# A change to a kernel

A Trainium2 kernel in raw Bass. Each change is traced through the code before it is run; then its result is given, and at the end why.

## The reference

~~~python
import numpy as np
import jax
import jax.numpy as jnp
def _softmax(x, axis=-1):
    return jax.nn.softmax(x, axis=axis)
def _gelu(x):
    return jax.nn.gelu(x, approximate=True)
def _silu(x):
    return jax.nn.silu(x)
def _sigmoid(x):
    return jax.nn.sigmoid(x)
def _layernorm(x, axis=-1, eps=1e-05):
    m = jnp.mean(x, axis=axis, keepdims=True)
    v = jnp.var(x, axis=axis, keepdims=True)
    return (x - m) / jnp.sqrt(v + eps)
def _scatter_add(tgt, idx, src, axis=0):
    return tgt.at[idx].add(src)
def _segment_sum(src, seg, n):
    return jax.ops.segment_sum(src, seg, n)
kernel_name = 'mk_seq_postln_d1_jaxref_r4_f3a9bd'
def setup_inputs(seed: int=0):
    np.random.seed(seed)
    _w = jnp.asarray
    def _L0_attn_setup():
        import jax, jax.numpy as jnp
        import numpy as np
        B, L, D = (2, 512, 256)
        H = 16
        DH = D // H
        def rope_tables(seq_len, dim):
            inv_freq = 1.0 / 10000.0 ** (jnp.arange(0, dim, 2, dtype=jnp.float32) / dim)
            t = jnp.arange(seq_len, dtype=jnp.float32)
            freqs = jnp.outer(t, inv_freq)
            emb = jnp.concatenate([freqs, freqs], -1)
            return (jnp.cos(emb), jnp.sin(emb))
        def rotate_half(x):
            x1, x2 = (x[..., :x.shape[-1] // 2], x[..., x.shape[-1] // 2:])
            return jnp.concatenate([-x2, x1], axis=-1)
        key = jax.random.key(seed)
        k1, k2, k3 = jax.random.split(key, 3)
        x = jax.random.normal(k1, (B, L, D), dtype=jnp.float32)
        Wqkv = jax.random.normal(k2, (D, 3 * D), dtype=jnp.float32) / np.sqrt(D)
        Wo = jax.random.normal(k3, (D, D), dtype=jnp.float32) / np.sqrt(D)
        return {'x': x, 'Wqkv': Wqkv, 'Wo': Wo}
    _L0_attn_in = _L0_attn_setup()
    def _L0_ffn_setup():
        import jax, jax.numpy as jnp
        import numpy as np
        D, H, O, E, TOPK = (256, 1024, 256, 8, 2)
        B, S = (4, 256)
        key = jax.random.key(seed)
        ks = jax.random.split(key, 12)
        std = 0.02
        return {'hidden_states': jax.random.normal(ks[0], (B, S, D), dtype=jnp.float32), 'norm_weight': jnp.ones((D,), dtype=jnp.float32), 'router_w': jax.random.normal(ks[1], (E, D), dtype=jnp.float32) * std, 'sw1': jax.random.normal(ks[2], (D, H), dtype=jnp.float32) * (1.0 / np.sqrt(D)), 'sb1': jnp.zeros((H,), dtype=jnp.float32), 'sw2': jax.random.normal(ks[3], (H, O), dtype=jnp.float32) * (1.0 / np.sqrt(H)), 'sb2': jnp.zeros((O,), dtype=jnp.float32), 'ew1': jax.random.normal(ks[4], (E, D, H), dtype=jnp.float32) * (1.0 / np.sqrt(D)), 'eb1': jnp.zeros((E, H), dtype=jnp.float32), 'ew2': jax.random.normal(ks[5], (E, H, O), dtype=jnp.float32) * (1.0 / np.sqrt(H)), 'eb2': jnp.zeros((E, O), dtype=jnp.float32)}
    _L0_ffn_in = _L0_ffn_setup()
    _d = {'L0_attn_x': _L0_attn_in['x'], 'L0_attn_Wqkv': _L0_attn_in['Wqkv'], 'L0_attn_Wo': _L0_attn_in['Wo'], 'L0_ffn_norm_weight': _L0_ffn_in['norm_weight'], 'L0_ffn_router_w': _L0_ffn_in['router_w'], 'L0_ffn_sw1': _L0_ffn_in['sw1'], 'L0_ffn_sb1': _L0_ffn_in['sb1'], 'L0_ffn_sw2': _L0_ffn_in['sw2'], 'L0_ffn_sb2': _L0_ffn_in['sb2'], 'L0_ffn_ew1': _L0_ffn_in['ew1'], 'L0_ffn_eb1': _L0_ffn_in['eb1'], 'L0_ffn_ew2': _L0_ffn_in['ew2'], 'L0_ffn_eb2': _L0_ffn_in['eb2']}
    _x0 = _d['L0_attn_x']
    _d['L0_attn_x'] = jax.random.normal(jax.random.fold_in(jax.random.key(seed), 1), (8, 512, 256), dtype=_x0.dtype)
    del _x0
    return _d
def reference(L0_attn_x, L0_attn_Wqkv, L0_attn_Wo, L0_ffn_norm_weight, L0_ffn_router_w, L0_ffn_sw1, L0_ffn_sb1, L0_ffn_sw2, L0_ffn_sb2, L0_ffn_ew1, L0_ffn_eb1, L0_ffn_ew2, L0_ffn_eb2):
    def _L0_attn_ref(x, Wqkv, Wo):
        import jax, jax.numpy as jnp
        import numpy as np
        B, L, D = (2, 512, 256)
        H = 16
        DH = D // H
        def rope_tables(seq_len, dim):
            inv_freq = 1.0 / 10000.0 ** (jnp.arange(0, dim, 2, dtype=jnp.float32) / dim)
            t = jnp.arange(seq_len, dtype=jnp.float32)
            freqs = jnp.outer(t, inv_freq)
            emb = jnp.concatenate([freqs, freqs], -1)
            return (jnp.cos(emb), jnp.sin(emb))
        def rotate_half(x):
            x1, x2 = (x[..., :x.shape[-1] // 2], x[..., x.shape[-1] // 2:])
            return jnp.concatenate([-x2, x1], axis=-1)
        b, l, d = x.shape
        qkv = (x @ Wqkv).reshape(b, l, 3, H, DH)
        q, k, v = (qkv[:, :, 0], qkv[:, :, 1], qkv[:, :, 2])
        cos, sin = rope_tables(l, DH)
        cos = cos[:, None, :]
        sin = sin[:, None, :]
        q = q * cos + rotate_half(q) * sin
        k = k * cos + rotate_half(k) * sin
        scale = DH ** (-0.5)
        scores = jnp.einsum('bqhd,bkhd->bhqk', q, k) * scale
        attn = jax.nn.softmax(scores, axis=-1)
        out = jnp.einsum('bhqk,bkhd->bqhd', attn, v)
        out = out.reshape(b, l, d)
        return out @ Wo
    def _L0_ffn_ref(hidden_states, norm_weight, router_w, sw1, sb1, sw2, sb2, ew1, eb1, ew2, eb2):
        import jax, jax.numpy as jnp
        import numpy as np
        D, H, O, E, TOPK = (256, 1024, 256, 8, 2)
        B, S = (4, 256)
        b, s, d = hidden_states.shape
        var = jnp.mean(jnp.square(hidden_states), axis=-1, keepdims=True)
        normed = hidden_states * jax.lax.rsqrt(var + 1e-08) * norm_weight
        shared = jnp.maximum(normed @ sw1 + sb1, 0.0) @ sw2 + sb2
        flat = normed.reshape(-1, d)
        T = flat.shape[0]
        probs = jax.nn.sigmoid(flat @ router_w.T)
        scores, idx = jax.lax.top_k(probs, TOPK)
        w = scores / (jnp.sum(scores, axis=-1, keepdims=True) + 1e-06)
        comb = jnp.zeros((T, E), dtype=flat.dtype)
        comb = comb.at[jnp.arange(T)[:, None], idx].add(w)
        h = jnp.maximum(jnp.einsum('td,edh->teh', flat, ew1) + eb1[None, :, :], 0.0)
        eo = jnp.einsum('teh,eho->teo', h, ew2) + eb2[None, :, :]
        routed = jnp.einsum('teo,te->to', eo, comb)
        return shared + routed.reshape(b, s, -1)
    x = L0_attn_x
    x = _layernorm(x + _L0_attn_ref(x, L0_attn_Wqkv, L0_attn_Wo), axis=-1)
    x = _layernorm(x + _L0_ffn_ref(x, L0_ffn_norm_weight, L0_ffn_router_w, L0_ffn_sw1, L0_ffn_sb1, L0_ffn_sw2, L0_ffn_sb2, L0_ffn_ew1, L0_ffn_eb1, L0_ffn_ew2, L0_ffn_eb2), axis=-1)
    return x
_drawn_inputs = setup_inputs
def setup_inputs(seed=0):
    import zlib
    import numpy as np
    out = dict(_drawn_inputs(seed))
    spreads = {'L0_ffn_norm_weight': (1.0, 0.2),
     'L0_ffn_sb1': (0.0, 0.1),
     'L0_ffn_sb2': (0.0, 0.1),
     'L0_ffn_eb1': (0.0, 0.1),
     'L0_ffn_eb2': (0.0, 0.1)}
    factors = {}
    for name, (base, spread) in spreads.items():
        noise = np.random.default_rng([zlib.crc32(name.encode()), seed]).standard_normal(out[name].shape)
        drawn = base * np.exp(spread * noise) if base else spread * noise
        out[name] = jnp.asarray(drawn.astype(out[name].dtype))
    for name, factor in factors.items():
        out[name] = (out[name] * factor).astype(out[name].dtype)
    return out
~~~

## The kernel

This version passes the check below. Parts that the changes do not touch are left out, as marked.

~~~python
from contextlib import ExitStack
import concourse.bass as bass
from concourse import mybir
import numpy as np
F32 = mybir.dt.float32
F32R = mybir.dt.float32r
BF16 = mybir.dt.bfloat16
U32 = mybir.dt.uint32
I32 = mybir.dt.int32
ALU = mybir.AluOpType
ACT = mybir.ActivationFunctionType
AX_X = mybir.AxisListType.X
P = 128
class Steps:
    def __init__(self, nc, ctx, tag):
        self.nc, self.ctx, self.tag = nc, ctx, tag
    def sb(self, name, shape, dt):
        return self.ctx.enter_context(self.nc.sbuf_tensor(f"{self.tag}_{name}", shape, dt))
    def ps(self, name, shape, dt):
        return self.ctx.enter_context(self.nc.psum_tensor(f"{self.tag}_{name}", shape, dt))
    def sem(self, name):
        return self.ctx.enter_context(self.nc.semaphore(f"{self.tag}_{name}"))
def attention(nc, xT, Wqkv, rope_cos, rope_sin, attn_out, slots_x):
    D, T = xT.shape
    DH, L = rope_cos.shape[2], P * rope_cos.shape[1]
    H = D // DH
    B = T // L
    NT = L // P
    DC = D // P
# ... lines 30 to 52 left out
    with ExitStack() as ctx:
# ... lines 54 to 60 left out
        xh = a.sb("xh", [P, 2, DC, L], F32R)
        xl = a.sb("xl", [P, 2, DC, L], F32R)
        zero = a.sb("zero", [P, 2048], F32)
        ident = a.sb("ident", [P, P], BF16)
# ... lines 65 to 86 left out
        s_w = a.sem("w_loaded")
# ... lines 88 to 121 left out
        def wait(eng, it, s, v, per_group):
            if it is None and v <= 0:
                return
            assert v > 0, (v, s)
            eng.wait_ge(s, at(it, v, per_group))
        def groups(eng, period, after_loop=None):
# ... lines 128 to 142 left out
        block = ctx.enter_context(nc.Block())
# ... lines 144 to 363 left out
        def _(dve):
            LINKS = 4
            done = [0]
            def link(ins):
                ins.then_inc(s_dve, 1)
                done[0] += 1
# ... lines 370 to 441 left out
            dve.wait_ge(s_w, 48)
# ... lines 443 to 460 left out
                        for k in range(4):
                            split_max(p + 1, k, it)
# ... lines 463 to 474 stand in the diff
        rw = a.sb("rw", [P, DC, E], F32)
        nw = a.sb("nw", [P, D], F32)
        ident = a.sb("ident", [P, P], F32)
        eps = a.sb("eps", [P, 2], F32)
        at = a.sb("at", [P, 2, NT, D], F32)
# ... lines 480 to 482 left out
        sq = a.sb("sq", [P, D], F32)
        st = a.sb("st", [P, 4, 6], F32)
# ... lines 485 to 495 stand in the diff
        s_tcp = a.sem("attn_copied")
        s_prj = a.sem("projected")
        s_y = a.sem("residual_added")
        s_var = a.sem("variance")
        s_sd = a.sem("deviation")
# ... lines 501 to 503 left out
        s_row = a.sem("normed")
# ... lines 505 to 509 left out
        block = ctx.enter_context(nc.Block())
        @block.sync
        def _(sp):
            sp.dma_start(wo[:, :, :], Wo.rearrange("(c p) n -> p c n", p=P)).then_inc(s_w, 16)
            sp.dma_start(rw[:, :, :], router_wT.rearrange("(c p) e -> p c e", p=P)).then_inc(s_w, 16)
            sp.dma_start(nw[:, :], norm_w.partition_broadcast(P)).then_inc(s_w, 16)
            a_blk = attn.rearrange("(b t p) d -> b p t d", t=NT, p=P)
            x_blk = x.rearrange("(b t p) d -> b p t d", t=NT, p=P)
            for b in range(NB):
                if b >= 2:
# ... lines 520 to 525 stand in the diff
                lambda: pool.memset(ident[:, :], 0.0),
                lambda: pool.affine_select(out=ident[:, :], in_=ident[:, :], compare_op=ALU.not_equal, fill=1.0,
                                           base=0, pattern=[[-1, P]], channel_multiplier=1),
                lambda: pool.memset(eps[:, 0:1], 1e-5),
                lambda: pool.memset(eps[:, 1:2], 1e-8),
# ... lines 531 to 536 stand in the diff
        @block.tensor
        def _(pe):
            pe.wait_ge(s_id, 2)
            pe.wait_ge(s_w, 48)
            for slot in range(SLOTS):
                turn, proj, norm, route = stages(slot, (0, 1, 5, 6))
                if turn is not None:
# ... lines 544 to 549 left out
                    for c in range(DC):
                        ins = pe.transpose(psT[i % 2][:, c * P:(c + 1) * P], at[:, b % 2, t, c * P:(c + 1) * P], ident[:, :])
                    ins.then_inc(s_ttr, 1)
                if proj is not None:
# ... lines 554 to 557 left out
                    for c in range(DC):
                        ins = pe.matmul(psP[i % 2][:, 0:D], aT[:, i % 2, c * P:(c + 1) * P], wo[:, c, :],
                                        start=(c == 0), stop=(c == DC - 1))
                    ins.then_inc(s_prj, 1)
                if norm is not None:
                    i = norm
                    pe.wait_ge(s_row, i + 1)
# ... lines 565 to 571 stand in the diff
                    pe.wait_ge(s_ncp, i + 1)
                    if i >= 2:
                        pe.wait_ge(s_lcp, i - 1)
                    for c in range(DC):
                        ins = pe.matmul(psL[i % 2][:, 0:E], m.rowsT[:, c, i * P:(i + 1) * P], rw[:, c, :],
                                        start=(c == 0), stop=(c == DC - 1))
                    ins.then_inc(s_log, 1)
        @block.scalar
        def _(act):
            act.wait_ge(s_id, 4)
            for slot in range(SLOTS):
                turn, dev, rms, norm, route = stages(slot, (0, 2, 3, 5, 6))
                if turn is not None:
                    i = turn
                    act.wait_ge(s_ttr, i + 1)
# ... lines 587 to 592 stand in the diff
                    act.activation(sd[:, i % 4, 0:1], mv[:, i % 4, 1:2], ACT.Sqrt, bias=eps[:, 0:1]).then_inc(s_sd, 1)
                if rms is not None:
                    i = rms
                    act.wait_ge(s_x1, i + 1)
                    act.activation(sq[:, :], m.acc[:, i, :], ACT.Square, accum_out=ms[:, i % 4, :]).then_inc(s_ms, 1)
                    act.wait_ge(s_ms, i + 1)
                    act.activation(sd[:, i % 4, 2:3], ms[:, i % 4, :], ACT.Sqrt, bias=eps[:, 1:2], scale=1.0 / D).then_inc(s_rms, 1)
                if norm is not None:
                    i = norm
                    act.wait_ge(s_ntr, i + 1)
                    act.activation(m.rowsT[:, :, i * P:(i + 1) * P], psN[i % 2][:, 0:D].rearrange("p (c q) -> p c q", c=DC),
                                   ACT.Copy).then_inc(s_ncp, 1)
                if route is not None:
                    i = route
                    act.wait_ge(s_log, i + 1)
                    act.activation(m.logits[:, i, :], psL[i % 2][:, 0:E], ACT.Copy).then_inc(s_lcp, 1)
        @block.vector
        def _(dve):
            done = [0]
            def link(ins):
                ins.then_inc(s_dve, 1)
                done[0] += 1
                dve.wait_ge(s_dve, done[0])
            dve.wait_ge(s_w, 48)
            for slot in range(SLOTS):
                proj, dev, rms = stages(slot, (1, 3, 4))
                if dev is not None:
                    i = dev
                    dve.wait_ge(s_sd, i + 1)
                    link(dve.reciprocal(sd[:, i % 4, 1:2], sd[:, i % 4, 0:1]))
                    dve.tensor_scalar(m.acc[:, i, :], y[:, i % 4, :], mv[:, i % 4, 0:1], sd[:, i % 4, 1:2],
                                      ALU.subtract, ALU.mult).then_inc(s_x1, 1)
                if rms is not None:
# ... lines 626 to 632 stand in the diff
                    b, t = i // NT, i % NT
                    if t == 0:
                        dve.wait_ge(s_in[b % 2], 32 * (b // 2 + 1))
                    dve.wait_ge(s_prj, i + 1)
                    dve.tensor_tensor(y[:, i % 4, :], psP[i % 2][:, 0:D], xr[:, b % 2, t, :], ALU.add).then_inc(s_y, 1)
# ... lines 638 to 660 stand in the diff
        prb = a.sb("prb", [P, TILES, E], F32)
        key = a.sb("key", [P, TILES, E], F32)
        oh = a.sb("oh", [P, 2, TILES, E], F32)
        both = a.sb("both", [P, TILES, E], F32)
        top = a.sb("top", [P, 2, TILES], F32)
        kt = a.sb("kt", [P, TILES], F32)
        den = a.sb("den", [P, TILES], F32)
        tot = a.sb("tot", [P, E, TILES], F32)
        cum = a.sb("cum", [P, E, TILES], F32)
# ... lines 670 to 672 left out
        base = a.sb("base", [P, E], F32)
        pos = a.sb("pos", [P, TILES, E], F32)
# ... lines 675 to 695 stand in the diff
        rev = mk[:, 0:E]
        thr = mk[:, E:E + MOST]
        idx = mk[:, E + MOST:E + MOST + NL]
        first = mk[:, E + MOST + NL:E + MOST + NL + TILES]
        assert marks.shape[1] == E + MOST + NL + TILES
        block = ctx.enter_context(nc.Block())
        @block.sync
# ... lines 703 to 752 stand in the diff
            def link(ins):
                ins.then_inc(s_dve, 1)
                done[0] += 1
                dve.wait_ge(s_dve, done[0])
            def over_experts(v):
                return v.unsqueeze(2).to_broadcast([P, TILES, E])
# ... lines 759 to 766 left out
            def choose():
# ... lines 768 to 774 left out
                dve.tensor_tensor(both[:, :, :], oh[:, 0, :, :], oh[:, 1, :, :], ALU.add).then_inc(s_both, 1)
# ... lines 776 to 779 left out
            def place():
# ... lines 781 to 793 left out
                link(dve.tensor_tensor(pos[:, :, :], pos[:, :, :], over_tiles(base[:, :]), ALU.add))
                for k in range(2):
                    link(dve.tensor_tensor(key[:, :, :], pos[:, :, :], oh[:, k, :, :], ALU.mult))
                    link(dve.reduce_sum(spot[:, k, :], key[:, :, :], AX_X))
                dve.tensor_copy(m.slot[:, :, :], spot[:, :, :]).then_inc(s_slot, 1)
                link(dve.tensor_tensor(past[:, :, :], idx.unsqueeze(2).to_broadcast([P, NL, E]),
                                       cb[:, :].unsqueeze(1).to_broadcast([P, NL, E]), ALU.is_ge))
# ... lines 801 to 829 stand in the diff
    DC, HC = D // P, HID // P
    LT = m.list_tile
    NL = m.tile_expert.shape[1]
    RT = LT // P
    WP = 4
    HP = HC // WP
    assert NL % 2 == 0 and RT * D == 512 and RT == 2
    with ExitStack() as ctx:
        a = Steps(nc, ctx, "exp")
        ident = a.sb("ident", [P, P], F32)
        w1 = a.sb("w1", [P, 2, DC, HID], F32)
        w2 = a.sb("w2", [P, 2, HC, D], F32)
        b1 = a.sb("b1", [P, 2, HC], F32)
        b2 = a.sb("b2", [P, 2, D], F32)
# ... lines 844 to 848 left out
        xh = a.sb("xh", [P, 2, DC, LT], F32R)
        xl = a.sb("xl", [P, 2, DC, LT], F32R)
        h32 = a.sb("h32", [P, 4, LT], F32)
        hh = a.sb("hh", [P, HC, LT], F32R)
        hl = a.sb("hl", [P, HC, LT], F32R)
        ys = a.sb("ys", [P, 2, RT, D], F32)
        psT = a.ps("psT", [P, 512], F32)
        psU = [a.ps(f"psU{i}", [P, 512], F32) for i in range(4)]
        psD = [a.ps(f"psD{i}", [P, 512], F32) for i in range(RT)]
# ... lines 858 to 862 left out
        s_xh, s_xl = a.sem("rows_hi"), a.sem("rows_lo")
        s_w1h, s_w1l = a.sem("w1_hi"), a.sem("w1_lo")
        s_w2h, s_w2l = a.sem("w2_hi"), a.sem("w2_lo")
        s_up = a.sem("up")
        s_rel = a.sem("relu")
        s_hh, s_hl = a.sem("hidden_hi"), a.sem("hidden_lo")
        s_dn = a.sem("down")
        s_y = a.sem("outputs")
        s_st = [a.sem(f"stored{i}") for i in range(2)]
# ... lines 872 to 877 left out
        class Tile:
            def __init__(self, k, it, base=0):
                self.k, self.it, self.base = k, it, base
                self.j = k + 2 * base if it is None else k + 2 * base + it * 2
                self.first = it is None and base == 0
            def wait(self, eng, s, per_tile, off):
                v = per_tile * (self.k + 2 * self.base) + off
                if self.it is None:
                    if v > 0:
                        eng.wait_ge(s, v)
                else:
                    assert v + 2 * per_tile > 0
                    eng.wait_ge(s, v + self.it * (2 * per_tile))
# ... lines 891 to 897 left out
        def run(eng, tile, peel_last):
            for k in range(2):
                tile(Tile(k, None))
            with eng.Fori(1, NL // 2 - (1 if peel_last else 0)) as it:
                for k in range(2):
                    tile(Tile(k, it))
            if peel_last:
                for k in range(2):
                    tile(Tile(k, None, NL // 2 - 1))
# ... lines 907 to 912 left out
        block = ctx.enter_context(nc.Block())
        @block.sync
        def _(sp):
            def tile(t):
                k, j = t.k, t.j
                e = sp.value_load(m.tile_expert[0:1, bass.ds(j, 1)], min_val=0, max_val=E - 1)
                t.wait(sp, s_tr, 1, -1)
                sp.dma_start(xs[:, k], x_tile[bass.ds(j, 1)].rearrange("o p r d -> p (o r) d")).then_inc(s_x[k], 16)
                t.wait(sp, s_w1l, WP, -WP)
                sp.dma_start(w1[:, k], ew1[bass.ds(e, 1)].rearrange("o (c p) h -> p (o c) h", p=P)).then_inc(s_w1[k], 16)
                t.wait(sp, s_rel, HC, -HC)
                sp.dma_start(b1[:, k, :], eb1c[bass.ds(e, 1)].rearrange("o p h -> p (o h)")).then_inc(s_w1[k], 16)
                t.wait(sp, s_w2l, WP, -WP)
                sp.dma_start(w2[:, k], ew2[bass.ds(e, 1)].rearrange("o (c p) d -> p (o c) d", p=P)).then_inc(s_w2[k], 16)
                t.wait(sp, s_y, RT, -RT)
                sp.dma_start(b2[:, k, :], eb2[bass.ds(e, 1), :].to_broadcast([P, D])).then_inc(s_w2[k], 16)
            run(sp, tile, False)
        @block.gpsimd
        def _(pool):
            pool.memset(ident[:, :], 0.0).then_inc(s_id, 1)
            pool.wait_ge(s_id, 1)
            pool.affine_select(out=ident[:, :], in_=ident[:, :], compare_op=ALU.not_equal, fill=1.0,
                               base=0, pattern=[[-1, P]], channel_multiplier=1).then_inc(s_id, 1)
            def store(k, j):
                pool.dma_start(y_tile[bass.ds(j, 1)].rearrange("o p r d -> p (o r) d"), ys[:, k]).then_inc(s_st[k], 16)
            def tile(t):
                for q in range(WP):
                    t.wait(pool, s_w2h, WP, q + 1)
                    pool.tensor_tensor(w2_piece(w2l, q), w2_piece(w2[:, t.k], q), w2_piece(w2h, q).bitcast(F32),
                                       ALU.subtract).then_inc(s_w2l, 1)
                t.wait(pool, s_y, RT, RT)
                store(t.k, t.j)
            run(pool, tile, False)
            for k in range(2):
                pool.wait_ge(s_st[k], 16 * (NL // 2))
        @block.tensor
        def _(pe):
# ... lines 950 to 957 left out
            def tile(t):
                k = t.k
                t.wait(pe, s_xl, 1, 1)
                for h in range(HC):
# ... lines 962 to 965 left out
                    for c in range(DC):
                        pe.matmul(ps, w1h[:, c, cols], xh[:, k, c, :], start=(c == 0), stop=False)
                        pe.matmul(ps, w1h[:, c, cols], xl[:, k, c, :], start=False, stop=False)
                        ins = pe.matmul(ps, w1l[:, c, cols], xh[:, k, c, :], start=False, stop=(c == DC - 1))
# ... lines 970 to 972 left out
                for r in range(RT):
                    t.wait(pe, s_y, RT, r - 1)
                    for h in range(HC):
# ... lines 976 to 979 left out
                        ps, rows = psD[r][:, 0:D], slice(r * P, (r + 1) * P)
                        pe.matmul(ps, hh[:, h, rows], w2h[:, h, :], start=(h == 0), stop=False)
                        pe.matmul(ps, hh[:, h, rows], w2l[:, h, :], start=False, stop=False)
                        ins = pe.matmul(ps, hl[:, h, rows], w2h[:, h, :], start=False, stop=(h == HC - 1))
# ... lines 984 to 987 left out
        def _(act):
            def rows_hi(t):
                t.wait(act, s_tr, 1, 1)
                t.wait(act, s_up, HC, -HC)
                act.activation(xh[:, t.k], psT[:, :].rearrange("p (c r) -> p c r", c=DC), ACT.Copy).then_inc(s_xh, 1)
# ... lines 993 to 1002 left out
            def relu(t, h):
                t.wait(act, s_up, HC, h + 1)
                t.wait(act, s_hl, HC, h - 3)
                act.activation(h32[:, h % 4, :], psU[h % 4][:, 0:LT], ACT.Relu, bias=b1[:, t.k, h:h + 1]).then_inc(s_rel, 1)
# ... lines 1007 to 1020 left out
        def _(dve):
            def rows_lo(t):
                t.wait(dve, s_xh, 1, 1)
                dve.tensor_tensor(xl[:, t.k], psT[:, :].rearrange("p (c r) -> p c r", c=DC), xh[:, t.k].bitcast(F32),
                                  ALU.subtract).then_inc(s_xl, 1)
            def w1_lo(t, q):
                t.wait(dve, s_w1h, WP, q + 1)
                dve.tensor_tensor(w1_piece(w1l, q), w1_piece(w1[:, t.k], q), w1_piece(w1h, q).bitcast(F32),
                                  ALU.subtract).then_inc(s_w1l, 1)
            def split_hidden(t, h):
                t.wait(dve, s_rel, HC, h + 1)
                dve.tensor_copy(hh[:, h, :], h32[:, h % 4, :]).then_inc(s_hh, 1)
            def split_hidden_lo(t, h):
                t.wait(dve, s_hh, HC, h + 1)
                dve.tensor_tensor(hl[:, h, :], h32[:, h % 4, :], hh[:, h, :].bitcast(F32), ALU.subtract).then_inc(s_hl, 1)
            def output(t, r):
                if r == 0:
                    t.wait_pair(dve, s_w2, 32, 32)
                    t.wait_pair(dve, s_st, 16, 0)
                t.wait(dve, s_dn, RT, r + 1)
                dve.tensor_tensor(ys[:, t.k, r, :], psD[r][:, 0:D], b2[:, t.k, :], ALU.add).then_inc(s_y, 1)
# ... lines 1042 to 1054 left out
            rows_lo(Tile(0, None))
            for q in range(WP):
                w1_lo(Tile(0, None), q)
            run(dve, tile, True)
def combine(nc, slots_y, out, m):
# ... lines 1060 to 1065 stand in the diff
        y = a.sb("y", [P, R, D], F32)
# ... lines 1067 to 1078 stand in the diff
        s_dve = a.sem("vector_chain")
        block = ctx.enter_context(nc.Block())
        @block.gpsimd
        def _(pool):
            for i in range(TILES):
                if i >= R:
                    pool.wait_ge(s_y, i - R + 1)
                for k in range(2):
                    pool.indirect_dma_start(g[:, i % R, k, :], None, slots_y,
                                            bass.IndirectOffsetOnAxis(ap=m.slot[:, k, i:i + 1], axis=0)).then_inc(s_g[i % R], 16)
        @block.vector
        def _(dve):
            done = [0]
            def link(ins):
                ins.then_inc(s_dve, 1)
# ... lines 1094 to 1103 stand in the diff
                    link(dve.bn_stats(st[:, r, :], y[:, r, :]))
                    dve.bn_aggr(mv[:, r, :], st[:, r, :]).then_inc(s_var, 1)
                if i >= 1:
                    j = i - 1
# ... lines 1108 to 1122 stand in the diff
                sp.wait_ge(s_o, i + 1)
                sp.dma_start(out[i * P:(i + 1) * P, :], o[:, i % R, :]).then_inc(s_st[i % R], 16)
# ... lines 1125 to 1138 stand in the diff
        self.tile_expert = a.sb("tile_expert", [P, lists], I32)
def layer(nc, x, xT, Wqkv, rope_cos, rope_sin, Wo, norm_w, router_wT, sw1, sb1c, sw2, sb2,
          ew1, eb1c, ew2, eb2, tri, marks, out):
    T, D = x.shape
    E = ew1.shape[0]
    LT = 256
    slots = 2 * T + E * LT
    attn = nc.dram_tensor("attn_rows", (T, D), F32, kind="Internal").ap()
    slots_x = nc.dram_tensor("slots_x", (slots, D), F32, kind="Internal").ap()
# ... lines 1148 to 1156 stand in the diff
           L0_ffn_sw2, L0_ffn_sb2, L0_ffn_ew1, L0_ffn_eb1, L0_ffn_ew2, L0_ffn_eb2):
    import concourse.bacc as bacc
    from concourse.bass_utils import run_bass_kernel_spmd
    x = np.asarray(L0_attn_x)
    B, L, D = x.shape
    T = B * L
    x2 = np.ascontiguousarray(x.reshape(T, D))
    E, _, HID = L0_ffn_ew1.shape
    DH, LT = 16, 256
# ... lines 1166 to 1171 left out
    tri = np.triu(np.ones((P, P), np.float32), 1)
    lists = 2 * T // LT + E
    marks = np.concatenate([
        np.arange(E, 0, -1), LT * np.arange(T // LT), np.arange(lists), np.arange(T // P) > 0,
    ]).astype(np.float32)
    marks = np.ascontiguousarray(np.broadcast_to(marks, (P, marks.size)))
# ... lines 1178 to 1203 left out
~~~

## The check

Each version is built for the chip and then run in the instruction-level simulator with its race detector on. The run must end, and the outputs must be finite and agree with the reference within bounds. A version can fail by a data race, a semaphore race, a deadlock, NaN or inf, wrong values, a read of memory that it has not written, or a refusal by the build. The simulator fills memory that was never written with NaN and refuses most reads of bytes that still belong to an earlier tile.

## Change 1, to the kernel above

~~~diff
--- before.py
+++ after.py
@@ -463,12 +463,15 @@
             def after_loop():
                 done[0] += LINKS * BODY * (PASSES - 1)
             groups(dve, period, after_loop)
-def norm_and_route(nc, x, attn, Wo, norm_w, router_wT, m):
+EARLY_BLOCKS = 10
+def norm_and_route(nc, x, attn, Wo, norm_w, router_wT, sw1, sb1c, sw2, sb2, rows, m):
     T, D = x.shape
     DC, NT = D // P, 4
     E = router_wT.shape[1]
     NB = T // (NT * P)
     TILES = NB * NT
+    SWP = DC * sw1.shape[1] // 512
+    SPLIT_FROM = 6
     with ExitStack() as ctx:
         a = Steps(nc, ctx, "nrm")
         wo = a.sb("wo", [P, DC, D], F32)
@@ -485,11 +488,15 @@
         mv = a.sb("mv", [P, 4, 2], F32)
         sd = a.sb("sd", [P, 4, 4], F32)
         ms = a.sb("ms", [P, 4, 1], F32)
+        sw = [a.sb(f"sw{i}", [P, SWP, 512], F32) for i in range(2)]
         psT = [a.ps(f"psT{i}", [P, 512], F32) for i in range(2)]
         psP = [a.ps(f"psP{i}", [P, 512], F32) for i in range(2)]
         psN = [a.ps(f"psN{i}", [P, 512], F32) for i in range(2)]
         psL = [a.ps(f"psL{i}", [P, 512], F32) for i in range(2)]
         s_w = a.sem("weights")
+        s_sw = a.sem("shared_weights")
+        s_swh, s_swl = a.sem("shared_hi"), a.sem("shared_lo")
+        s_b2 = a.sem("bias_added")
         s_in = [a.sem(f"rows_loaded{i}") for i in range(2)]
         s_id = a.sem("identity")
         s_ttr = a.sem("attn_turned")
@@ -520,6 +527,13 @@
                     sp.wait_ge(s_y, NT * (b - 1))
                 sp.dma_start(at[:, b % 2], a_blk[b]).then_inc(s_in[b % 2], 16)
                 sp.dma_start(xr[:, b % 2], x_blk[b]).then_inc(s_in[b % 2], 16)
+                if b == 1:
+                    for w, src in ((sw[0], sw1), (sw[1], sw2)):
+                        n = src.shape[1]
+                        sp.dma_start(w[:, :, :].rearrange("p a b -> p (a b)").rearrange("p (c n) -> p c n", n=n),
+                                     src.rearrange("(c p) n -> p c n", p=P)).then_inc(s_sw, 16)
+                    sp.dma_start(m.sb1[:, :], sb1c).then_inc(s_sw, 16)
+                    sp.dma_start(m.sb2[:, :], sb2.partition_broadcast(P)).then_inc(s_sw, 16)
         @block.gpsimd
         def _(pool):
             for k, step in enumerate((
@@ -531,6 +545,17 @@
             )):
                 step().then_inc(s_id, 1)
                 pool.wait_ge(s_id, k + 1)
+            pool.wait_ge(s_sw, 64)
+            for i in range(TILES):
+                pool.wait_ge(s_row, i + 1)
+                pool.tensor_tensor(m.acc[:, i, :], m.acc[:, i, :], m.sb2[:, :], ALU.add).then_inc(s_b2, 1)
+                if SPLIT_FROM - 5 <= i < SPLIT_FROM - 5 + 4 * SWP and (i - SPLIT_FROM + 5) % 2 == 0:
+                    q = (i - SPLIT_FROM + 5) // 2
+                    pool.wait_ge(s_swh, q + 1)
+                    pool.tensor_tensor(m.sw_lo[q // SWP][:, q % SWP, :], sw[q // SWP][:, q % SWP, :],
+                                       m.sw_hi[q // SWP][:, q % SWP, :].bitcast(F32), ALU.subtract).then_inc(s_swl, 1)
+            pool.wait_ge(s_b2, TILES)
+            pool.wait_ge(s_swl, 2 * SWP)
         SLOTS = TILES + 7
         def stages(slot, lags):
             return [slot - lag if 0 <= slot - lag < TILES else None for lag in lags]
@@ -565,7 +590,7 @@
                     if i >= 2:
                         pe.wait_ge(s_ncp, i - 1)
                     for c in range(DC):
-                        ins = pe.transpose(psN[i % 2][:, c * P:(c + 1) * P], m.rows[:, i, c * P:(c + 1) * P], ident[:, :])
+                        ins = pe.transpose(psN[i % 2][:, c * P:(c + 1) * P], rows[:, i, c * P:(c + 1) * P], ident[:, :])
                     ins.then_inc(s_ntr, 1)
                 if route is not None:
                     i = route
@@ -587,6 +612,10 @@
                     if i >= 2:
                         act.wait_ge(s_prj, i - 1)
                     act.activation(aT[:, i % 2, :], psT[i % 2][:, 0:D], ACT.Copy).then_inc(s_tcp, 1)
+                if SPLIT_FROM <= slot < SPLIT_FROM + 4 * SWP and (slot - SPLIT_FROM) % 2 == 0:
+                    q = (slot - SPLIT_FROM) // 2
+                    act.wait_ge(s_sw, 64)
+                    act.activation(m.sw_hi[q // SWP][:, q % SWP, :], sw[q // SWP][:, q % SWP, :], ACT.Copy).then_inc(s_swh, 1)
                 if dev is not None:
                     i = dev
                     act.wait_ge(s_var, i + 1)
@@ -626,7 +655,7 @@
                     i = rms
                     dve.wait_ge(s_rms, i + 1)
                     link(dve.reciprocal(sd[:, i % 4, 3:4], sd[:, i % 4, 2:3]))
-                    dve.scalar_tensor_tensor(m.rows[:, i, :], m.acc[:, i, :], sd[:, i % 4, 3:4], nw[:, :],
+                    dve.scalar_tensor_tensor(rows[:, i, :], m.acc[:, i, :], sd[:, i % 4, 3:4], nw[:, :],
                                              ALU.mult, ALU.mult).then_inc(s_row, 1)
                 if proj is not None:
                     i = proj
@@ -638,23 +667,100 @@
                     dve.wait_ge(s_y, i + 1)
                     link(dve.bn_stats(st[:, i % 4, :], y[:, i % 4, :]))
                     dve.bn_aggr(mv[:, i % 4, :], st[:, i % 4, :]).then_inc(s_var, 1)
-def shared_and_dispatch(nc, sw1, sb1c, sw2, sb2, tri, marks, slots_x, m):
-    D, HID = sw1.shape
-    DC, HC = D // P, HID // P
+class Nth:
+    def __init__(self, k, it=None, base=0):
+        self.k, self.it, self.base = k, it, base
+        self.parity = k % 2
+        self.n = k if it is None else k + it * 2
+    def is_number(self, n):
+        return self.it is None and self.k == n
+    def next(self):
+        return Nth(self.k + 1, self.it)
+    def before(self):
+        return Nth(self.k - 1, self.it)
+    def wait(self, eng, s, per, off):
+        v = per * self.k + off
+        if self.it is None:
+            if v > 0:
+                eng.wait_ge(s, v)
+        else:
+            assert v + 2 * per > 0
+            eng.wait_ge(s, v + self.it * (2 * per))
+class Shared:
+    def __init__(self, a, m, first):
+        self.m, self.first = m, first
+        self.DC, self.D = m.rowsT.shape[1], m.acc.shape[2]
+        self.HC = m.sb1.shape[1]
+        self.BL = 2 * P
+        self.xh = a.sb("xh", [P, 2, self.DC, self.BL], F32R)
+        self.xl = a.sb("xl", [P, 2, self.DC, self.BL], F32R)
+        self.h32 = a.sb("h32", [P, 4, self.BL], F32)
+        self.hh = a.sb("hh", [P, self.HC, self.BL], F32R)
+        self.hl = a.sb("hl", [P, self.HC, self.BL], F32R)
+        self.psU = [a.ps(f"psU{i}", [P, 512], F32) for i in range(4)]
+        self.psD = [a.ps(f"psD{i}", [P, 2, self.D], F32) for i in range(2)]
+        self.rows_hi_ready, self.rows_lo_ready = a.sem("rows_hi"), a.sem("rows_lo")
+        self.up_done = a.sem("up")
+        self.hi_ready, self.lo_ready = a.sem("hidden_hi"), a.sem("hidden_lo")
+        self.down_done = a.sem("down")
+        self.added = a.sem("added")
+    def rows_of(self, n):
+        return self.m.rowsT[:, :, bass.ds(n.n * self.BL + self.first * P, self.BL)]
+    def rows_hi(self, act, n):
+        n.wait(act, self.up_done, self.HC, -self.HC)
+        act.activation(self.xh[:, n.parity], self.rows_of(n), ACT.Copy).then_inc(self.rows_hi_ready, 1)
+    def rows_lo(self, dve, n):
+        n.wait(dve, self.rows_hi_ready, 1, 1)
+        dve.tensor_tensor(self.xl[:, n.parity], self.rows_of(n), self.xh[:, n.parity].bitcast(F32),
+                          ALU.subtract).then_inc(self.rows_lo_ready, 1)
+    def up(self, pe, n):
+        hi, lo, x = self.m.sw1_hi, self.m.sw1_lo, n.parity
+        n.wait(pe, self.rows_lo_ready, 1, 1)
+        for h in range(self.HC):
+            n.wait(pe, self.hi_ready, self.HC, h - 3)
+            ps, cols = self.psU[h % 4][:, 0:self.BL], slice(h * P, (h + 1) * P)
+            for c in range(self.DC):
+                pe.matmul(ps, hi[:, c, cols], self.xh[:, x, c, :], start=(c == 0), stop=False)
+                pe.matmul(ps, hi[:, c, cols], self.xl[:, x, c, :], start=False, stop=False)
+                ins = pe.matmul(ps, lo[:, c, cols], self.xh[:, x, c, :], start=False, stop=(c == self.DC - 1))
+            ins.then_inc(self.up_done, 1)
+    def relu(self, act, n, h):
+        n.wait(act, self.up_done, self.HC, h + 1)
+        n.wait(act, self.lo_ready, self.HC, h - 3)
+        src = self.psU[h % 4][:, 0:self.BL]
+        act.activation(self.h32[:, h % 4, :], src, ACT.Relu, bias=self.m.sb1[:, h:h + 1])
+        act.activation(self.hh[:, h, :], src, ACT.Relu, bias=self.m.sb1[:, h:h + 1]).then_inc(self.hi_ready, 1)
+    def hidden_lo(self, eng, n, h):
+        n.wait(eng, self.hi_ready, self.HC, h + 1)
+        eng.tensor_tensor(self.hl[:, h, :], self.h32[:, h % 4, :], self.hh[:, h, :].bitcast(F32),
+                          ALU.subtract).then_inc(self.lo_ready, 1)
+    def down(self, pe, n):
+        hi, lo = self.m.sw2_hi, self.m.sw2_lo
+        n.wait(pe, self.added, 1, -1)
+        for r in range(2):
+            rows = slice(r * P, (r + 1) * P)
+            for h in range(self.HC):
+                if r == 0:
+                    n.wait(pe, self.lo_ready, self.HC, h + 1)
+                ps = self.psD[n.parity][:, r, :]
+                pe.matmul(ps, self.hh[:, h, rows], hi[:, h, :], start=(h == 0), stop=False)
+                pe.matmul(ps, self.hh[:, h, rows], lo[:, h, :], start=False, stop=False)
+                ins = pe.matmul(ps, self.hl[:, h, rows], hi[:, h, :], start=False, stop=(h == self.HC - 1))
+        ins.then_inc(self.down_done, 1)
+    def add(self, dve, n):
+        n.wait(dve, self.down_done, 1, 1)
+        acc = self.m.acc[:, bass.ds(n.n * 2 + self.first, 2), :]
+        dve.tensor_tensor(acc, self.psD[n.parity][:, :, :], acc, ALU.add).then_inc(self.added, 1)
+def shared_and_dispatch(nc, tri, marks, slots_x, rows, m):
     TILES, E = m.logits.shape[1], m.logits.shape[2]
-    BL = 512
-    NB = TILES * P // BL
-    NT = BL // P
+    NB = m.early_blocks
+    RANK_AFTER = 1
+    POOLED = 2
     LT = m.list_tile
     NL = m.tile_expert.shape[1]
     MOST = TILES * P // LT
     with ExitStack() as ctx:
         a = Steps(nc, ctx, "shr")
-        w1 = a.sb("w1", [P, DC, HID], F32)
-        w2 = a.sb("w2", [P, HC, D], F32)
-        b1 = a.sb("b1", [P, HC], F32)
-        b2 = a.sb("b2", [P, D], F32)
-        hT = a.sb("hT", [P, 2, HC, BL], F32)
         trs = a.sb("trs", [P, P], F32)
         ones = a.sb("ones", [P, P], F32)
         mk = a.sb("mk", [P, marks.shape[1]], F32)
@@ -675,21 +781,13 @@
         spot = a.sb("spot", [P, 2, TILES], F32)
         past = a.sb("past", [P, NL, E], F32)
         tef = a.sb("tef", [P, NL], F32)
-        psU = [a.ps(f"psU{i}", [P, BL], F32) for i in range(4)]
-        psD = [a.ps(f"psD{i}", [P, 512], F32) for i in range(2)]
+        shared = Shared(a, m, 0)
         psR = a.ps("psR", [P, 512], F32)
         psC = a.ps("psC", [P, 512], F32)
-        s_w = a.sem("weights")
         s_k = a.sem("constants")
-        s_up = a.sem("up")
-        s_rel = a.sem("relu")
-        s_relv = a.sem("relu_vector")
-        s_dn = a.sem("down")
-        s_add = a.sem("added")
         s_sig = a.sem("probabilities")
         s_both = a.sem("experts_marked")
         s_rank = a.sem("ranks")
-        s_tot = a.sem("totals_read")
         s_slot = a.sem("slots")
         s_sc = a.sem("rows_scattered")
         s_dve = a.sem("vector_chain")
@@ -703,50 +801,36 @@
         def _(sp):
             sp.dma_start(mk[:, :], marks).then_inc(s_k, 16)
             sp.dma_start(trs[:, :], tri).then_inc(s_k, 16)
-            sp.dma_start(w1[:, :, :], sw1.rearrange("(c p) h -> p c h", p=P)).then_inc(s_w, 16)
-            sp.dma_start(b1[:, :], sb1c).then_inc(s_w, 16)
-            sp.dma_start(b2[:, :], sb2.partition_broadcast(P)).then_inc(s_w, 16)
-            sp.dma_start(w2[:, :, :], sw2.rearrange("(c p) o -> p c o", p=P)).then_inc(s_w, 16)
+        def run(eng, blocks):
+            for n in range(POOLED):
+                blocks(Nth(n))
+            with eng.Fori(1, NB // 2 - 1) as it:
+                for k in range(2):
+                    blocks(Nth(k, it))
+            for n in range(NB - 2, NB):
+                blocks(Nth(n))
         @block.tensor
         def _(pe):
-            pe.wait_ge(s_w, 64)
-            for b in range(NB):
-                for h in range(HC):
-                    n = b * HC + h
-                    if n >= 4:
-                        pe.wait_ge(s_rel if n % 2 == 0 else s_relv, (n - 4) // 2 + 1)
-                    for c in range(DC):
-                        ins = pe.matmul(psU[n % 4][:, :], w1[:, c, h * P:(h + 1) * P], m.rowsT[:, c, b * BL:(b + 1) * BL],
-                                        start=(c == 0), stop=(c == DC - 1))
-                    ins.then_inc(s_up, 1)
-                if b == 0:
+            def do(n):
+                shared.up(pe, n)
+                if n.is_number(RANK_AFTER):
                     pe.wait_ge(s_both, 1)
                     pe.wait_ge(s_k, 32)
                     flat = both[:, :, :].rearrange("p t e -> p (t e)")
                     pe.matmul(psR[:, 0:TILES * E], trs[:, :], flat, start=True, stop=True)
                     pe.matmul(psC[:, 0:TILES * E], ones[:, :], flat, start=True, stop=True).then_inc(s_rank, 1)
-                for t in range(NT):
-                    i = b * NT + t
-                    if i >= 2:
-                        pe.wait_ge(s_add, i - 1)
-                    for h in range(HC):
-                        if t == 0:
-                            n = b * HC + h
-                            pe.wait_ge(s_rel if n % 2 == 0 else s_relv, n // 2 + 1)
-                        ins = pe.matmul(psD[i % 2][:, 0:D], hT[:, b % 2, h, t * P:(t + 1) * P], w2[:, h, :],
-                                        start=(h == 0), stop=(h == HC - 1))
-                    ins.then_inc(s_dn, 1)
+                shared.down(pe, n)
+            run(pe, do)
         @block.scalar
         def _(act):
+            def do(n):
+                for h in range(shared.HC):
+                    shared.relu(act, n, h)
+                    if h == 3 and not n.is_number(NB - 1):
+                        shared.rows_hi(act, n.next())
             act.activation(prb[:, :, :], m.logits[:, :, :], ACT.Sigmoid).then_inc(s_sig, 1)
-            act.wait_ge(s_w, 64)
-            for b in range(NB):
-                if b >= 2:
-                    act.wait_ge(s_dn, NT * (b - 1))
-                for h in range(0, HC, 2):
-                    n = b * HC + h
-                    act.wait_ge(s_up, n + 1)
-                    act.activation(hT[:, b % 2, h, :], psU[n % 4][:, :], ACT.Relu, bias=b1[:, h:h + 1]).then_inc(s_rel, 1)
+            shared.rows_hi(act, Nth(0))
+            run(act, do)
         @block.vector
         def _(dve):
             done = [0]
@@ -801,29 +885,35 @@
                 link(dve.reduce_sum(tef[:, :], past[:, :, :], AX_X))
                 link(dve.tensor_scalar(tef[:, :], tef[:, :], float(E - 1), None, ALU.min))
                 link(dve.tensor_copy(m.tile_expert[:, :], tef[:, :]))
+            def do(n):
+                for h in range(shared.HC):
+                    shared.hidden_lo(dve, n, h)
+                    if h == 4 and not n.is_number(NB - 1):
+                        shared.rows_lo(dve, n.next())
+                    if h == 4:
+                        shared.add(dve, n.before())
+            shared.rows_lo(dve, Nth(0))
             choose()
-            dve.wait_ge(s_w, 64)
-            for b in range(NB):
-                for h in range(1, HC, 2):
-                    n = b * HC + h
-                    if b >= 2 and h == 1:
-                        dve.wait_ge(s_dn, NT * (b - 1))
-                    dve.wait_ge(s_up, n + 1)
-                    dve.tensor_scalar(hT[:, b % 2, h, :], psU[n % 4][:, :], b1[:, h:h + 1], 0.0, ALU.add, ALU.max).then_inc(s_relv, 1)
-                if b == 0:
-                    place()
-                for t in range(NT):
-                    i = b * NT + t
-                    link(dve.tensor_tensor(m.acc[:, i, :], m.acc[:, i, :], b2[:, :], ALU.add))
-                    dve.wait_ge(s_dn, i + 1)
-                    dve.tensor_tensor(m.acc[:, i, :], psD[i % 2][:, 0:D], m.acc[:, i, :], ALU.add).then_inc(s_add, 1)
+            shared.rows_lo(dve, Nth(1))
+            shared.rows_lo(dve, Nth(2))
+            shared.add(dve, Nth(0))
+            place()
+            with dve.Fori(1, NB // 2 - 1) as it:
+                for k in range(2):
+                    do(Nth(k, it))
+            for n in range(NB - 2, NB):
+                do(Nth(n))
+            shared.add(dve, Nth(NB - 1))
         @block.gpsimd
         def _(pool):
+            for n in range(POOLED):
+                for h in range(shared.HC):
+                    shared.hidden_lo(pool, Nth(n), h)
             pool.wait_ge(s_slot, 1)
             for i in range(TILES):
                 for k in range(2):
                     pool.indirect_dma_start(slots_x, bass.IndirectOffsetOnAxis(ap=m.slot[:, k, i:i + 1], axis=0),
-                                            m.rows[:, i, :], None).then_inc(s_sc, 16)
+                                            rows[:, i, :], None).then_inc(s_sc, 16)
             pool.wait_ge(s_sc, 16 * 2 * TILES)
 def experts(nc, slots_x, ew1, eb1c, ew2, eb2, slots_y, m):
     E, D, HID = ew1.shape
@@ -1060,6 +1150,8 @@
     T, D = out.shape
     TILES = T // P
     R = 4
+    NB = TILES // 2 - m.early_blocks
+    SPAN = 4
     with ExitStack() as ctx:
         a = Steps(nc, ctx, "out")
         g = a.sb("g", [P, R, 2, D], F32)
@@ -1067,12 +1159,14 @@
         o = a.sb("o", [P, R, D], F32)
         st = a.sb("st", [P, R, 6], F32)
         mv = a.sb("mv", [P, R, 2], F32)
-        sd = a.sb("sd", [P, R, 2], F32)
+        sd = a.sb("sd", [P, R, 3], F32)
+        shared = Shared(a, m, 2 * m.early_blocks)
         eps = a.sb("eps", [P, 1], F32)
         s_g = [a.sem(f"gathered{i}") for i in range(R)]
         s_eps = a.sem("eps_set")
         s_var = a.sem("variance")
         s_sd = a.sem("deviation")
+        s_nm = a.sem("mean_scaled")
         s_o = a.sem("normed")
         s_y = a.sem("summed")
         s_st = [a.sem(f"stored{i}") for i in range(R)]
@@ -1094,10 +1188,21 @@
                 done[0] += 1
                 dve.wait_ge(s_dve, done[0])
             dve.memset(eps[:, :], 1e-5).then_inc(s_eps, 1)
+            shared.rows_lo(dve, Nth(0))
             for i in range(TILES + 1):
+                n, h = i // SPAN, 2 * (i % SPAN)
+                if n < NB and h < shared.HC:
+                    shared.hidden_lo(dve, Nth(n), h)
+                    shared.hidden_lo(dve, Nth(n), h + 1)
+                if h == 4 and n + 1 < NB:
+                    shared.rows_lo(dve, Nth(n + 1))
+                if h == 4 and 1 <= n <= NB:
+                    shared.add(dve, Nth(n - 1))
                 if i < TILES:
                     r = i % R
                     dve.wait_ge(s_g[r], 32 * (i // R + 1))
+                    if i >= R:
+                        dve.wait_ge(s_o, i - R + 1)
                     link(dve.scalar_tensor_tensor(y[:, r, :], g[:, r, 0, :], m.gate[:, 0, i:i + 1], m.acc[:, i, :], ALU.mult, ALU.add))
                     dve.scalar_tensor_tensor(y[:, r, :], g[:, r, 1, :], m.gate[:, 1, i:i + 1], y[:, r, :], ALU.mult, ALU.add).then_inc(s_y, 1)
                     dve.wait_ge(s_y, i + 1)
@@ -1108,15 +1213,33 @@
                     r = j % R
                     dve.wait_ge(s_sd, j + 1)
                     link(dve.reciprocal(sd[:, r, 1:2], sd[:, r, 0:1]))
-                    if j >= R:
-                        dve.wait_ge(s_st[r], 16 * (j // R))
-                    dve.tensor_scalar(o[:, r, :], y[:, r, :], mv[:, r, 0:1], sd[:, r, 1:2], ALU.subtract, ALU.mult).then_inc(s_o, 1)
+                    dve.scalar_tensor_tensor(sd[:, r, 2:3], mv[:, r, 0:1], -1.0, sd[:, r, 1:2], ALU.mult, ALU.mult).then_inc(s_nm, 1)
+        @block.tensor
+        def _(pe):
+            for n in range(NB):
+                shared.up(pe, Nth(n))
+                shared.down(pe, Nth(n))
         @block.scalar
         def _(act):
+            shared.rows_hi(act, Nth(0))
             act.wait_ge(s_eps, 1)
-            for i in range(TILES):
-                act.wait_ge(s_var, i + 1)
-                act.activation(sd[:, i % R, 0:1], mv[:, i % R, 1:2], ACT.Sqrt, bias=eps[:, 0:1]).then_inc(s_sd, 1)
+            for i in range(TILES + 1):
+                n, h = i // SPAN, 2 * (i % SPAN)
+                if n < NB and h < shared.HC:
+                    shared.relu(act, Nth(n), h)
+                    shared.relu(act, Nth(n), h + 1)
+                if h == 4 and n + 1 < NB:
+                    shared.rows_hi(act, Nth(n + 1))
+                if i < TILES:
+                    act.wait_ge(s_var, i + 1)
+                    act.activation(sd[:, i % R, 0:1], mv[:, i % R, 1:2], ACT.Sqrt, bias=eps[:, 0:1]).then_inc(s_sd, 1)
+                if i >= 1:
+                    j = i - 1
+                    r = j % R
+                    act.wait_ge(s_nm, j + 1)
+                    if j >= R:
+                        act.wait_ge(s_st[r], 16 * (j // R))
+                    act.activation(o[:, r, :], y[:, r, :], ACT.Identity, bias=sd[:, r, 2:3], scale=sd[:, r, 1:2]).then_inc(s_o, 1)
         @block.sync
         def _(sp):
             for i in range(TILES):
@@ -1125,14 +1248,29 @@
             for r in range(R):
                 sp.wait_ge(s_st[r], 16 * (TILES // R))
 class Carried:
-    def __init__(self, nc, ctx, T, D, E, list_tile):
+    def __init__(self, nc, ctx, T, D, E, HID, list_tile):
         a = Steps(nc, ctx, "all")
         n = T // P
         self.list_tile = list_tile
         lists = 2 * T // list_tile + E
+        self.early_blocks = EARLY_BLOCKS
         self.acc = a.sb("acc", [P, n, D], F32)
-        self.rows = a.sb("rows", [P, n, D], F32)
         self.rowsT = a.sb("rowsT", [P, D // P, T], F32)
+        self.sw_hi = [a.sb(f"sw{i + 1}_hi", [P, D // P * HID // 512, 512], F32R) for i in range(2)]
+        self.sw_lo = [a.sb(f"sw{i + 1}_lo", [P, D // P * HID // 512, 512], F32R) for i in range(2)]
+        for i, cols in enumerate((HID, D)):
+            for part, t in (("hi", self.sw_hi[i]), ("lo", self.sw_lo[i])):
+                v = t[:, :, :].rearrange("p a b -> p (a b)").rearrange("p (c n) -> p c n", n=cols)
+                if i == 0 and part == "hi":
+                    self.sw1_hi = v
+                elif i == 0:
+                    self.sw1_lo = v
+                elif part == "hi":
+                    self.sw2_hi = v
+                else:
+                    self.sw2_lo = v
+        self.sb1 = a.sb("sb1", [P, HID // P], F32)
+        self.sb2 = a.sb("sb2", [P, D], F32)
         self.logits = a.sb("logits", [P, n, E], F32)
         self.gate = a.sb("gate", [P, 2, n], F32)
         self.slot = a.sb("slot", [P, 2, n], U32)
@@ -1148,9 +1286,10 @@
     slots_y = nc.dram_tensor("slots_y", (slots, D), F32, kind="Internal").ap()
     attention(nc, xT, Wqkv, rope_cos, rope_sin, attn, slots_x)
     with ExitStack() as ctx:
-        m = Carried(nc, ctx, T, D, E, LT)
-        norm_and_route(nc, x, attn, Wo, norm_w, router_wT, m)
-        shared_and_dispatch(nc, sw1, sb1c, sw2, sb2, tri, marks, slots_x, m)
+        m = Carried(nc, ctx, T, D, E, sw1.shape[1], LT)
+        with nc.sbuf_tensor("all_rows", [P, T // P, D], F32) as rows:
+            norm_and_route(nc, x, attn, Wo, norm_w, router_wT, sw1, sb1c, sw2, sb2, rows, m)
+            shared_and_dispatch(nc, tri, marks, slots_x, rows, m)
         experts(nc, slots_x, ew1, eb1c, ew2, eb2, slots_y, m)
         combine(nc, slots_y, out, m)
 def kernel(L0_attn_x, L0_attn_Wqkv, L0_attn_Wo, L0_ffn_norm_weight, L0_ffn_router_w, L0_ffn_sw1, L0_ffn_sb1,
~~~

### Trace

1. Hunks in order.
   - `norm_and_route`: loads both shared weights and biases on `s_sw`. ACT rounds them into `m.sw_hi` (`s_swh`). Pool forms `m.sw_lo` (`s_swl`) and adds `m.sb2` into `m.acc` (`s_b2`). `m.rows` becomes `rows`.
   - New `Nth` and `Shared`: hi/lo split MLP over 256-row blocks, with `psU` (4 banks), `psD` (2 banks) and seven semaphores.
   - `shared_and_dispatch`: runs blocks 0..9 with a loop; Pool makes the low parts of blocks 0 and 1, DVE the rest.
   - `combine`: runs the other blocks between tiles; ACT does the final normalisation (`s_nm`, `sd` column 2).
   - `Carried` and `layer`: weight pieces are carried; `rows` is freed before `experts`.

2. Sizes. T=4096, so `TILES`=32, HC=8, DC=2, SWP=2*1024/512=4. The early phase has `NB`=10, covering tiles 0..19. `combine` has 16-10=6 blocks from tile 20.

3. Norm splits. ACT splits at slots 6,8,..,20, q=0..7. Pool takes i=1,3,..,15, also q=0..7, waiting on `s_swh` q+1. The final `pool.wait_ge(s_swl, 2 * SWP)` expects 8, which matches. Could ACT at `act.wait_ge(s_sw, 64)` block SP? The four loads are issued at b=1, before SP's first `s_y` wait at b=2, so it cannot. No other engine waits on Pool here.

4. Pool's add into `m.acc[:, i, :]`: is another engine still reading it? Readers are ACT's Square, before `s_ms`/`s_rms`, and the DVE op that increments `s_row`. Pool waits on `s_row` i+1, after both. Its operands are in SBUF, legal for Pool.

5. Views. `sw[0]` holds 2048 values per partition, seen as (2,1024); `sw[1]` as (8,256). The piecewise split runs over the flat bytes, and the `sw1_hi`/`sw2_hi` views regroup the same bytes with cols HID and D. Every byte of both is written.

6. `Nth` arithmetic. `Fori(1, NB // 2 - 1)` gives it=1..3, blocks 2..7; 8 and 9 are peeled. `before()` at k=0 gives k=-1, parity 1, n=2*it-1, and `down_done` waits for 0+2*it, which is n+1. `next()` at k=1 gives n=2*it+2, parity 0. The asserts hold: -8+16, -3+16, -1+2, 0+2.

7. `xh`/`xl` reuse. `rows_hi(n)` waits for `up_done` 8(n-1), meaning `up(n-2)` completed. That had waited for `rows_lo(n-2)`, so its DVE reader is closed too. `rows_lo(n)` follows `rows_hi_ready` n+1.

8. `relu` makes two writes and only the second increments `hi_ready`. Can `hidden_lo` see an unwritten `h32`? Both are on ScalarE, whose queue the Trainium skill's PSUM page gives as strict FIFO, and the increment fires on the later one's completion; the earlier write is behind it. The slot `h32[h % 4]` is protected by `lo_ready` 8n+h-3. PE's reuse of `psU[h % 4]` waits for `hi_ready` 8n+h-3, past both reads.

9. `hh[:, h]` reuse: `down(n-1)` reads it. `relu(n,h)` waits for `up_done` 8n+h+1, raised by matmuls after `down(n-1)`. The Trainium skill's TensorE page states that matmuls start and complete in program order, so the read is finished. `hl` follows through `hi_ready`.

10. `lo_ready` has two incrementers, Pool for 0..15 and DVE from 16. Could a DVE increment satisfy a wait meant for Pool's 16th? `relu(2,0)` only asks for 13, which looks loose. But it also asks for `up_done` 17, and PE issues `up(2)` after `down(1)`, whose h=7 wait needs `lo_ready` 16. All Pool increments come first; the sets are ordered.

11. `psD`: r=0 and r=1 share one bank, but the groups are sequential, so the second `start` only clears bits of a finished sum. `down(n)` waits for `added` n-1, so `add(n-2)` has read the bank. Banks: 4+2+2=8 early, 6 in `combine`.

12. Early-phase progress. DVE: `rows_lo(0)`, `choose`, `rows_lo(1)` (needs ACT's h=3 of block 0, with Pool feeding `lo_ready`), `rows_lo(2)` (ACT's h=3 of block 1), `add(0)`, `place()`. PE after `up(1)` waits on `s_both`, already raised by `choose`, and on `s_k`. Then `do(2)` adds block 1 and so on; `add(9)` closes. No cycle appears. `psR` and `psC` are written once. Pool's scatter comes after its low parts and waits on `s_slot`.

13. `s_tot` and `s_w` are removed. No printed surviving line uses them there; the middle of `place()` is left out, so nothing is concluded from it.

14. `combine` schedule. DVE iteration i does `hidden_lo` for blocks i//4 below 6. `add(n-1)` falls at i=4n+2: `add(0)` at 6, `add(5)` at 26, covering tiles 20,21 and 30,31. Tile 30 is read at i=30, after several `link` waits on later DVE instructions, so the addition has landed.

15. `combine` cycles. ACT iteration i needs DVE's `s_nm` from iteration i. DVE iteration i needs `hi_ready` from ACT's opening relus of i, `s_sd` i from ACT iteration i-1, and `s_o` i-3 from ACT iteration i-3. `relu(n,h+1)` needs `lo_ready` 8n+h-2; DVE iteration i-1 gave 8n+h. At i=4(n+1), `up(n+1)` sits behind `down(n)`, needing DVE iteration 4n+3, already past. Each dependence points earlier in the interleaving.

16. `combine` buffers. The former DVE wait on `s_st` moved to ACT, the new writer of `o`. `y[:, r]` is rewritten after `s_o` i-3, when ACT has read tile i-4. `sd` columns 1 and 2 of tile j are rewritten after that same wait at iteration j. `mv` is read by ACT's Sqrt before `s_sd` and by DVE before `s_nm`. The value y*rstd + (-mean*rstd) equals the old one. The `link` after `reciprocal` closes the read of `sd` column 1.

17. Space. `rows` (32768 bytes) leaves `Carried` and four weight sets of 8192 enter, so `experts` grows by 1024+32 bytes. Its left-out buffers prevent a total; the growth is small. Norm with `sw` (16384), `rows` and the carried ~101000 comes to roughly 178 KB, below 208 KiB.

18. Precision: three float32r products of hi/lo parts keep nearly fp32 accuracy, and routing logits are untouched. Nothing printed fails. The riskiest new access is the handover of `lo_ready` from Pool to DVE, closed by `n.wait(pe, self.lo_ready, self.HC, h + 1)` in `down(1)` ahead of `up(2)`. Forecast: the version should pass.

Verdict before the run: it passes the check (chance of passing: 82 in 100).

### Result

The version passed the check.

## Why change 1 passed

A near version gave wrong values:

~~~text
output 0 (8, 512, 256): relative error 1.396e-01 (under 2e-2 is asked for); farthest at (7, 357, 97): 1.4352772235870361 for -1.2544177770614624
~~~

From that version to this one:

~~~diff
--- before.py
+++ after.py
@@ -1152,5 +1152,5 @@
     R = 4
     NB = TILES // 2 - m.early_blocks
-    SPAN = 5
+    SPAN = 4
     with ExitStack() as ctx:
         a = Steps(nc, ctx, "out")
~~~

In `combine`, DVE must add a late block's shared output into `m.acc` before the same loop reads those tiles. Nothing but program order arranges this: `shared.add(dve, Nth(n - 1))` stands under `if h == 4 and 1 <= n <= NB`, with `n, h = i // SPAN, 2 * (i % SPAN)`, so block k is added at i = SPAN*(k+1)+2. `Shared(a, m, 2 * m.early_blocks)` puts block k on tiles 20+2k and 21+2k.

With `SPAN = 4`, block 5 is added at i=26, ahead of i=30 and i=31, which read its tiles. Block 0 is added at 6 and read at 20.

With `SPAN = 5`, block 4 is added at 27, still before tile 28. Block 5 is added only at i=32, the extra trip of `range(TILES + 1)`, after tiles 30 and 31 were read without their shared term. DVE does both accesses and waits (`link`) after each read before it goes on to the add, so the simulator has no race to report; the values are finite and wrong.

The message fits: (7, 357) is row 7*512+357 = 3941, which lies in tile 30 (rows 3840 to 3967). That the error is confined to tiles 30 and 31 is likely, since the message prints only its farthest point. The rule comes from the code.

On a chip. No chip run of this version is shown, and a pass in the simulator leaves that open.

The trace in hindsight. The forecast was right, and step 14 decided it: "`add(5)` at 26, covering tiles 20,21 and 30,31" recounts correctly.

Step 3's "No other engine waits on Pool here" is false: `pe.wait_ge(s_id, 2)` and `act.wait_ge(s_id, 4)` wait on Pool, though those increments precede its `s_sw` wait.

Step 6's "-8+16" never occurs: in the loop `rows_hi` receives `next()` with k 1 or 2, giving 0+16 and 8+16.

Step 12's "with Pool feeding `lo_ready`" is false for `rows_lo(1)`: relus 0 to 3 of block 0 ask for no `lo_ready`.

Steps 13 and 17 rested partly on left-out lines; the pass settles the build and the removed waits.

To carry over. When work is spread over the trips of another loop on one queue, compute for every block the trip that adds its result and the trip that reads it, the last block first: waits between the two accesses, as `link` makes here, prevent a race report but not a read that comes too early.
